# A change to a kernel

A Trainium2 kernel in raw Bass. Each change is traced through the code before it is run; then its result is given, and at the end why.

## The inputs

From the reference program:

~~~python
kernel_name = 'mk_dlrm_tower_d1_rec_r8_42eb0e'
~~~

The reference program's inputs, by name, type and shape:

~~~text
dense_ctx: float32 [512, 16]
ids: int32 [512, 39]
tbl_0: float32 [125000, 16]
tbl_1: float32 [12500, 16]
tbl_2: float32 [1250, 16]
tbl_3: float32 [1000, 16]
tbl_4: float32 [1250, 16]
tbl_5: float32 [1000, 16]
tbl_6: float32 [125000, 16]
tbl_7: float32 [1250, 16]
tbl_8: float32 [1250, 16]
tbl_9: float32 [125000, 16]
tbl_10: float32 [125000, 16]
tbl_11: float32 [12500, 16]
tbl_12: float32 [1250, 16]
tbl_13: float32 [125000, 16]
tbl_14: float32 [1000, 16]
tbl_15: float32 [125000, 16]
tbl_16: float32 [1250, 16]
tbl_17: float32 [1000, 16]
tbl_18: float32 [1250, 16]
tbl_19: float32 [1250, 16]
tbl_20: float32 [1000, 16]
tbl_21: float32 [1250, 16]
tbl_22: float32 [1000, 16]
tbl_23: float32 [125000, 16]
tbl_24: float32 [125000, 16]
tbl_25: float32 [1250, 16]
tbl_26: float32 [1250, 16]
tbl_27: float32 [125000, 16]
tbl_28: float32 [1000, 16]
tbl_29: float32 [125000, 16]
tbl_30: float32 [1250, 16]
tbl_31: float32 [1000, 16]
tbl_32: float32 [1250, 16]
tbl_33: float32 [1000, 16]
tbl_34: float32 [1250, 16]
tbl_35: float32 [125000, 16]
tbl_36: float32 [125000, 16]
tbl_37: float32 [1250, 16]
tbl_38: float32 [1250, 16]
W_top1: float32 [272, 512]
b_top1: float32 [512]
W_top2: float32 [512, 256]
b_top2: float32 [256]
W_top3: float32 [256, 1]
L0_rec_W0: float32 [1, 1521, 128]
L0_rec_W1: float32 [1, 4992, 128]
~~~

## The kernel

This version passes the check below. Parts that the changes do not touch are left out, as marked.

~~~python
from contextlib import ExitStack
import concourse.bass as bass
from concourse import mybir
F32 = mybir.dt.float32
BF16 = mybir.dt.bfloat16
F16 = mybir.dt.float16
F32R = mybir.dt.float32r
I32 = mybir.dt.int32
U8 = mybir.dt.uint8
ACT = mybir.ActivationFunctionType
ALU = mybir.AluOpType
B, M, D = 512, 39, 16
H = 128
CH = 128
NCH = B // CH
BB = 32
NB = CH // BB
GB = 8
NG = BB // GB
COLS = BB * D
P3 = 3 * M
PAIRS = M * (M + 1) // 2
NT = -(-PAIRS // 128)
FULL = NT - 1
LEFT = PAIRS - 128 * FULL
ROWS = [128] * FULL + [96]
DVE_ROUNDS = (1, 3, 5)
ACT_TO = [n - sum(m < n for m in DVE_ROUNDS) for n in range(NT + 1)]
DVE_TO = [n - ACT_TO[n] for n in range(NT + 1)]
LAG = 2
LAG1 = 4
LATE = (1, 3)
END = 32
G_AT = (3, 6)
MO = M + 1
QB = GB // 2
QC = MO * QB
HALF = D * QB
XBUFS = 3
K = NCH * NB
TILES = NT * K
RING = 4
RING2 = 8
HOT = 5
LATER = 4
DENSE, F1, F2 = 16, 512, 256
M1, M2 = F1 // 128, F2 // 128
SP = 125
VOCAB = [125000, 12500, 1250, 1000, 1250, 1000, 125000, 1250, 1250, 125000, 125000, 12500, 1250, 125000, 1000, 125000,
         1250, 1000, 1250, 1250, 1000, 1250, 1000, 125000, 125000, 1250, 1250, 125000, 1000, 125000, 1250, 1000, 1250,
         1000, 1250, 125000, 125000, 1250, 1250]
ORDER = [f for v in (1250, 1000) for f in range(M) if VOCAB[f] == v] + [f for f in range(M) if VOCAB[f] > 1250]
SETS = [(0, 8, 10), (8, 8, 10), (16, 9, 8)]
PAIRS_OF = [rows // 2 for _, _, rows in SETS]
E = 3 * 16
NS = 25
LOOKED = (3, 1, 1, 0)
PIECES = ((0, 16), (16, NS), (NS, M))
ACT_FIELDS = 5
def build_tower(nc, ids, tables, pair_w_a, pair_w_b, touches, select, w1, w_top1, w_dense, b_top1, w_top2, b_top2, w_top3,
                dense_t, ident_b, ident_f, own_row, ident_h, row_ids, small_tables, y):
    with ExitStack() as ctx:
        def sb(name, shape, dt=F32):
            return ctx.enter_context(nc.sbuf_tensor(name, shape, dt))
        def bank(name):
            return ctx.enter_context(nc.psum_tensor(name, [128, 512], F32))
        def sem(name):
            return ctx.enter_context(nc.semaphore(name))
# ... lines 69 to 83 left out
        wt2 = sb("wt2", [128, M1, F2])
        bt2 = sb("bt2", [128, M2])
        wt3 = sb("wt3", [128, M2])
        dense_sb = sb("dense_sb", [128, B])
        dense_h1 = sb("dense_h1", [128, M1, B - CH])
# ... lines 89 to 92 left out
        parts = sb("parts", [128, D, 3, M], BF16)
        x3 = sb("x3", [P3, 2, NB * NG * 2, D, QB], BF16)
        own = sb("own", [128, QB])
        xblk = sb("xblk", [128, XBUFS, NG, QB, MO])
        with ExitStack() as early:
            def sb_early(name, shape, dt=F32):
                return early.enter_context(nc.sbuf_tensor(name, shape, dt))
# ... lines 100 to 106 left out
            low_word = sb_early("low_word", [128, NS * D], I32)
            tab = [sb_early(f"tab{n}", [SP, w, rows, D]) for n, (_, w, rows) in enumerate(SETS)]
            tab_parts = [tab_parts0] + [sb_early(f"tab_parts{n}", [SP, *SETS[n][1:], 3, D], BF16) for n in (1, 2)]
            onehot = [sb_early(f"onehot{n}", [SP, PAIRS_OF[n], SETS[n][1], CH], BF16) for n in range(len(SETS))]
        prod = sb("prod", [128, RING, COLS])
        prod_hi = sb("prod_hi", [128, RING2, COLS], F32R)
        prod_lo = sb("prod_lo", [128, RING2, COLS], F32R)
        g_sb = sb("g_sb", [128, 2, MO, CH])
        x1h = sb("x1h", [H, COLS])
        x1_t = sb("x1_t", [128, NG * H])
        z2 = sb("z2", [128, CH])
        h1 = sb("h1", [128, M1, CH])
        h2 = sb("h2", [128, M2, CH])
        y_sb = sb("y_sb", [1, B])
        w1_sb = sb("w1_sb", [128, M, H])
        pair_bank = [bank("pair_bank0"), bank("pair_bank1")]
        turn_bank = bank("turn_bank")
        x1_bank = bank("x1_bank")
        x1_turn_bank = bank("x1_turn_bank")
        g_bank = [bank("g_bank0"), bank("g_bank1")]
        misc_bank = bank("misc_bank")
        h1_banks = ([turn_bank] * M1, [pair_bank[0], pair_bank[1], x1_bank, misc_bank])
        h2_banks = ([turn_bank] * M2, [turn_bank, g_bank[0]])
        y_bank = (turn_bank, g_bank[1])
        dense_bank = [x1_bank, x1_turn_bank, g_bank[0], g_bank[1]]
        id_bank = [turn_bank, x1_bank, g_bank[1], misc_bank]
        later_id_bank = [g_bank[0], x1_turn_bank]
        look_bank = [(pair_bank[0], pair_bank[1]), (g_bank[0], turn_bank), (x1_bank, g_bank[1])]
        ids_in = sem("ids_in")
        pair_w_in = sem("pair_w_in")
# ... lines 137 to 164 left out
        split_left = sem("split_left")
        split_mid = sem("split_mid")
        split_done = sem("split_done")
        turned = sem("turned")
        x3_a = sem("x3_a")
        x3_b = sem("x3_b")
        pair_sel = sem("pair_sel")
        sq_done = sem("sq_done")
        hi_act = sem("hi_act")
        hi_dve = sem("hi_dve")
        lo_done = sem("lo_done")
        pair_w_sum = sem("pair_w_sum")
        touched = sem("touched")
        pair_w_done = sem("pair_w_done")
        pair_w_split = sem("pair_w_split")
        own_in = sem("own_in")
        xt_done = sem("xt_done")
        xblk_ones = sem("xblk_ones")
        xblk_done = sem("xblk_done")
        l1_done = sem("l1_done")
        later_spread = sem("later_spread")
        later_ids_ok = sem("later_ids_ok")
        later_hot_done = sem("later_hot_done")
        later_row = sem("later_row")
        x1_kept = sem("x1_kept")
        x1_turned = sem("x1_turned")
        x1_done = sem("x1_done")
        g_mm = sem("g_mm")
        g_act = sem("g_act")
        g_dve = sem("g_dve")
        z2_mm = sem("z2_mm")
        z2_done = sem("z2_done")
        h1_mm = sem("h1_mm")
        h1_done = sem("h1_done")
        h2_mm = sem("h2_mm")
        h2_done = sem("h2_done")
        y_mm = sem("y_mm")
        y_kept = sem("y_kept")
        y_out = sem("y_out")
        def wait(eng, s, value):
            if value > 0:
                eng.wait_ge(s, value)
        def upper(ap):
            return ap.bitcast(BF16).rearrange("p (n two) -> p n two", two=2)[:, :, 1]
        def by_d(ap):
            return ap.rearrange("p (i d) -> p d i", d=D)
        def low_bytes(ap):
            return ap.rearrange("p f r d -> p (f r d)").bitcast(U8).rearrange(
                "p (n d four) -> p n four d", d=D, four=4)[:, :, 0:2, :]
        def pieces(c):
            return c + len(PIECES) + sum(late <= c for late in LATE)
        def wait_whole(eng, c, f1):
            if LOOKED[c]:
                eng.wait_ge(words_done, lookups(c) if c or f1 == M else sum(f + w <= f1 for f, w, _ in SETS))
            if c in LATE:
                eng.wait_ge(gathered[c], 16 * (END - first_gathered(c)))
                if f1 == M:
                    eng.wait_ge(gathered_end[c], 16 * (M - END))
            elif f1 == M:
                eng.wait_ge(gathered[c], gathers(c))
        def piece(c, f1):
            return [end for _, end in PIECES].index(f1) + 1 if c == 0 else pieces(c) - (f1 < M)
        def rows_before(n):
            return sum(PAIRS_OF[:n])
        def halved(bank):
            return bank[0:SP, :].bitcast(F16)
        def bank_fields(n):
            w = SETS[n][1]
            m = -(-w // 2)
            return (look_bank[n][0], 0, m), (look_bank[n][1], m, w - m)
        def looked_rows(bank, fields, row):
            return bank[:, 0:fields * 2 * E].rearrange("b (f r e) -> b f r e", r=2, e=E)[:, :, row, :]
        def picks(c, part):
            return len(SETS) + 2 * (c - 1) + part + 1
        def first_gathered(c):
            return (0, 8, 16, NS)[LOOKED[c]]
        def lookups(c):
            return sum(LOOKED[:c + 1])
        def gathers(c):
            return 16 * (M - first_gathered(c))
        def block_rows(k):
            return x3[:, k // NB % 2, k % NB * NG * 2:(k % NB + 1) * NG * 2, :, :].rearrange("p g d b -> p (g d b)")
        def hi(n):
            return prod_hi[0:ROWS[n % NT], n % RING2, :]
        def lo(n):
            return prod_lo[:, n % RING2, :] if n % NT < FULL else prod_hi[32:64, n % RING2, :]
        def g_cols(k, pair, half):
            b0 = (k % NB) * BB + pair * 2 * GB
            return g_sb[:, k // NB % 2, :, b0:b0 + 2 * GB].rearrange("p i (g h b) -> p i g h b", g=2, b=QB)[:, :, :, half, :]
        def g_bank_cols(half):
            return g_bank[half][:, 0:2 * QC].rearrange("p (g b i) -> p i g b", g=2, b=QB)
        block = ctx.enter_context(nc.Block())
        @block.sync
        def _(sp):
            sp.dma_start(ids_sb[:, :], ids).then_inc(ids_in, 16)
            sp.dma_start(eye_h[:, :], ident_h).then_inc(eye_in, 16)
            sp.dma_start(row_id[:, :, :], row_ids).then_inc(row_id_in, 16)
            sp.dma_start(own[:, :], own_row).then_inc(own_in, 16)
            for n, (f0, w, rows) in enumerate(SETS):
                for at in (slice(0, 112), slice(112, SP)):
                    sp.dma_start(tab[n][at, :, :, :], small_tables[n][at]).then_inc(tab_in[n], 16)
            sp.dma_start(idb[:, :], ident_b).then_inc(small_in, 16)
            sp.wait_ge(onehot_done, PAIRS_OF[0])
            sp.dma_start(wa[:, :, :], pair_w_a).then_inc(pair_w_in, 16)
            sp.dma_start(wb[:, :, :], pair_w_b).then_inc(pair_w_in, 16)
            sp.dma_start(touch[:, :, :], touches).then_inc(pair_w_in, 16)
            sp.dma_start(sel[:, :, :], select).then_inc(small_in, 16)
            sp.dma_start(wtd[:, :], w_dense).then_inc(dense_in, 16)
            sp.dma_start(dense_sb[:, :], dense_t).then_inc(dense_in, 16)
            sp.wait_ge(gathered[0], gathers(0))
            sp.dma_start(idf[:, :], ident_f).then_inc(idf_in, 16)
            for k in range(3):
                sp.wait_ge(xblk_done, k + 1)
                if k == 0:
                    sp.wait_ge(touched, 1)
                    sp.wait_ge(looked_up, len(SETS))
                    sp.wait_ge(pair_w_sum, 1)
                    sp.dma_start(w1_sb[:, :, :], w1.rearrange("(i j) h -> j i h", i=M)).then_inc(w1_in, 16)
                if k == 1:
                    sp.dma_start(wt1[:, :, :], w_top1.rearrange("(k p) n -> p k n", p=128)).then_inc(mlp_in, 16)
                    sp.dma_start(bt1[:, :], b_top1).then_inc(mlp_in, 16)
                if k == 2:
                    sp.dma_start(wt2[:, :, :], w_top2.rearrange("(k p) n -> p k n", p=128)).then_inc(mlp_in, 16)
                    sp.dma_start(bt2[:, :], b_top2).then_inc(mlp_in, 16)
                    sp.dma_start(wt3[:, :], w_top3).then_inc(mlp_in, 16)
            sp.wait_ge(y_kept, NCH)
            sp.dma_start(y, y_sb[:, :]).then_inc(y_out, 16)
            sp.wait_ge(y_out, 16)
        @block.gpsimd
        def _(pool):
            pool.wait_ge(ids_in, 16)
            for c in range(NCH):
                for f in range(first_gathered(c), M):
                    at = (c * M + f) * D
                    pool.indirect_dma_start(
                        out=emb[:, at:at + D], out_offset=None, in_=tables[f],
                        in_offset=bass.IndirectOffsetOnAxis(ap=ids_sb[:, c * M + f:c * M + f + 1], axis=0),
                    ).then_inc(gathered_end[c] if c in LATE and f >= END else gathered[c], 16)
        @block.tensor
        def _(pe):
            def turn(c, half, to):
                pe.wait_ge(split_first_done, pieces(c))
                pe.wait_ge(split_mid, pieces(c))
                pe.wait_ge(split_done, pieces(c))
                out = to[0:P3, :].bitcast(BF16).rearrange("p (d b) -> p d b", b=CH)
                for d in range(D // 2):
                    mm = pe.transpose(out[:, d, :], parts[:, half * D // 2 + d, :, :].rearrange("b q i -> b (q i)"),
                                      idb[:, :])
                mm.then_inc(turned, 1)
            def select_pair(n):
                k, t = divmod(n, NT)
                if n % (NT * NB) == 0:
                    pe.wait_ge(x3_a, k // NB + 1)
                    pe.wait_ge(x3_b, k // NB + 1)
                wait(pe, sq_done, n - 1)
                pe.matmul(pair_bank[n % 2][0:ROWS[t], :], sel[:, t, 0:ROWS[t]], block_rows(k),
                          start=True, stop=True).then_inc(pair_sel, 1)
            def turn_x(k):
                wait(pe, xblk_done, k)
                pe.wait_ge(x3_b, k // NB + 1)
                for g in range(NG):
                    mm = pe.matmul(misc_bank[:, g * MO:g * MO + M], block_rows(k)[:, g * H:(g + 1) * H],
                                   sel[:, 0, 0:M], start=True, stop=True)
                mm.then_inc(xt_done, 1)
            def layer1(n):
                k, t = divmod(n, NT)
                pe.wait_ge(lo_done, n + 1)
                if t == 0:
                    wait(pe, x1_kept, k)
                p = slice(0, ROWS[t])
                mm = pe.matmul(x1_bank[:, :], pair_w_hi[p, t, :], hi(n), start=(t == 0), stop=(t == FULL))
                if t < FULL:
                    pe.matmul(x1_bank[:, :], pair_w_hi[p, t, :], lo(n), start=False, stop=False)
                    mm = pe.matmul(x1_bank[:, :], pair_w_lo[p, t, :], hi(n), start=False, stop=False)
                mm.then_inc(l1_done, 1)
            def turn_x1(k):
                pe.wait_ge(x1_kept, k + 1)
                wait(pe, x1_done, k)
                c, j = divmod(k, NB)
                if j < 2 and c + 1 < NCH and LOOKED[c + 1]:
                    pe.wait_ge(picked, picks(c + 1, j))
                for g in range(NG):
                    mm = pe.transpose(x1_turn_bank[:, g * H:(g + 1) * H], x1h[:, g * 128:(g + 1) * 128], idf[:, :])
                mm.then_inc(x1_turned, 1)
            def contract_d(k, pair):
                if k == 0:
                    pe.wait_ge(dense_act, 2)
                if pair == 0:
                    pe.wait_ge(x1_done, k + 1)
                    pe.wait_ge(xblk_done, k + 1)
                wait(pe, g_act, 2 * k + pair)
                wait(pe, g_dve, 2 * k + pair)
                for at in range(2):
                    g = 2 * pair + at
                    for half in range(2):
                        rows = slice(half * HALF, (half + 1) * HALF)
                        mm = pe.matmul(g_bank[half][:, at * QC:(at + 1) * QC], x1_t[rows, g * H:(g + 1) * H],
                                       xblk[rows, k % XBUFS, g, :, :].rearrange("p b i -> p (b i)"), start=True, stop=True)
                mm.then_inc(g_mm, 1)
            def look_up_later(c, part, r0, r1):
                for r in range(r0, r1):
                    at = HOT * (2 * (c - 1) + part) + r
                    pe.wait_ge(later_hot_done, at + 1)
                    for f in range(LATER):
                        rows = tab_parts0[:, LATER * part + f, 2 * r:2 * r + 2, :, :]
                        mm = pe.matmul(x1_turn_bank[:, f * 2 * E:(f + 1) * 2 * E], later_hot[:, r, f, :],
                                       rows.rearrange("p r q d -> p (r q d)"), start=(r == 0 and f == 0),
                                       stop=(r == HOT - 1 and f == LATER - 1))
                    mm.then_inc(later_row, 1)
            def layer2(c, i0, i1):
                if i0 == 0:
                    pe.wait_ge(g_act, 2 * NB * (c + 1))
                    pe.wait_ge(g_dve, 2 * NB * (c + 1))
                    wait(pe, y_kept, c)
                for i in range(i0, i1):
                    mm = pe.matmul(turn_bank[:, 0:CH], w1_sb[:, i, :], g_sb[:, c % 2, i, :], start=(i == 0), stop=(i == M - 1))
                if i1 == M:
                    mm.then_inc(z2_mm, 1)
            def columns(banks, m):
                return banks[m][:, m * CH:(m + 1) * CH]
            def h1_part(c, m, part, last=False):
                cols = slice(m * 128, (m + 1) * 128)
                w, rows = ((wtd[:, cols], dense_sb[:, c * CH:(c + 1) * CH]), (wt1[:, 0, cols], g_sb[:, c % 2, M, :]),
                           (wt1[:, 1, cols], z2[:, :]))[part]
                return pe.matmul(columns(h1_banks[last], m), w, rows, start=(part == (not last)), stop=(part == 2))
            def dense_part(m):
                pe.matmul(dense_bank[m][:, 0:B - CH], wtd[:, m * 128:(m + 1) * 128], dense_sb[:, 0:B - CH], start=True,
                          stop=True).then_inc(dense_mm, 1)
            def mlp1(c):
                pe.wait_ge(z2_done, c + 1)
                for m in range(M1):
                    for part in (1, 2):
                        mm = h1_part(c, m, part)
                    mm.then_inc(h1_mm, 1)
            def last_mlp1():
                for m in range(M1):
                    h1_part(NCH - 1, m, 1, True)
                pe.wait_ge(z2_done, NCH)
                for m in range(M1):
                    h1_part(NCH - 1, m, 2, True).then_inc(h1_mm, 1)
            def mlp2(c, last=False):
                if not last:
                    pe.wait_ge(h1_done, M1 * (c + 1))
                for m in range(M2):
                    for q in range(M1):
                        if last and m == 0:
                            pe.wait_ge(h1_done, M1 * c + q + 1)
                        mm = pe.matmul(columns(h2_banks[last], m), wt2[:, q, m * 128:(m + 1) * 128], h1[:, q, :],
                                       start=(q == 0), stop=(q == M1 - 1))
                    mm.then_inc(h2_mm, 1)
            def mlp3(c, last=False):
                if not last:
                    pe.wait_ge(h2_done, M2 * (c + 1))
                for q in range(M2):
                    if last:
                        pe.wait_ge(h2_done, M2 * c + q + 1)
                    mm = pe.matmul(y_bank[last][0:1, 0:CH], wt3[:, q:q + 1], h2[:, q, :], start=(q == 0),
                                   stop=(q == M2 - 1))
                mm.then_inc(y_mm, 1)
            def step(n):
                c, j, t = n // (NT * NB), n // NT % NB, n % NT
# ... lines 426 to 428 left out
                if late and t == 0:
# ... lines 430 to 435 left out
                    layer1(m + 2)
                if n < TILES:
                    select_pair(n)
                if m >= 0 and (not late or t >= LAG1):
                    layer1(m)
                if late and t == 2:
                    layer1(m + 1)
                if t == 0 and n < TILES:
                    turn_x(n // NT)
                if u == 0 and k >= 1:
                    turn_x1(k - 1)
                if u in G_AT and k >= 1:
                    contract_d(k - 1, G_AT.index(u))
                if n >= TILES:
                    return
                if j in (1, 2) and t < 3 and c + 1 < NCH and LOOKED[c + 1]:
                    if t == 0:
                        wait(pe, x1_done, (n // NT - 1))
                    look_up_later(c + 1, j - 1, 2 * t, min(2 * t + 2, HOT))
                if j == 2 and c >= 1:
# ... lines 456 to 472 left out
            for f in range(NS):
                mm = pe.transpose(halved(id_bank[f // 8])[:, f % 8 * CH:(f % 8 + 1) * CH],
                                  half_h[:, 0, f:f + 1].to_broadcast([128, SP]), eye_h[:, :])
                if f % 8 == 7 or f == NS - 1:
                    mm.then_inc(id_spread, 1)
                if f == 7:
                    for c in range(1, NCH - 1):
                        for later in range(8):
                            mm = pe.transpose(halved(later_id_bank[c - 1])[:, later * CH:(later + 1) * CH],
                                              half_h[:, c, later:later + 1].to_broadcast([128, SP]), eye_h[:, :])
                        mm.then_inc(later_spread, 1)
            for n in range(len(SETS)):
                pe.wait_ge(tab_hi, n + 1)
# ... lines 486 to 491 left out
                for r in range(PAIRS_OF[n]):
                    pe.wait_ge(onehot_done, rows_before(n) + r + 1)
                    for bank, first, fields in bank_fields(n):
                        for f in range(fields):
                            rows = tab_parts[n][:, first + f, 2 * r:2 * r + 2, :, :]
                            mm = pe.matmul(bank[:, f * 2 * E:(f + 1) * 2 * E], onehot[n][:, r, first + f, :],
                                           rows.rearrange("p r q d -> p (r q d)"), start=(r == 0 and f == 0),
                                           stop=(r == PAIRS_OF[n] - 1 and f == fields - 1))
                mm.then_inc(looked_up, 1)
            pe.wait_ge(later_ids_ok, NCH - 2)
            pe.wait_ge(pair_w_in, 48)
            for w_pair in (wa, wb):
                for t in range(NT):
                    mm = pe.matmul(x1_turn_bank[0:M, 0:H], touch[0:ROWS[t], t, :], w_pair[0:ROWS[t], t, :],
                                   start=(w_pair is wa and t == 0), stop=(w_pair is wb and t == NT - 1))
            mm.then_inc(touched, 1)
            pe.wait_ge(small_in, 32)
            pe.wait_ge(picked, len(SETS))
# ... lines 510 to 527 left out
            pe.wait_ge(mlp_in, 16 * 5)
            for n in range(NB * NT, TILES):
                step(n)
            step(TILES)
            step(TILES + 1)
            mlp1(NCH - 2)
            step(TILES + 2)
            step(TILES + 3)
            mlp2(NCH - 2)
            turn_x1(K - 1)
            mlp3(NCH - 2)
            pe.wait_ge(xblk_done, K)
            for m in range(M1):
                h1_part(NCH - 1, m, 0, True)
            for pair in range(2):
                contract_d(K - 1, pair)
            layer2(NCH - 1, 0, M)
            last_mlp1()
# ... lines 546 to 548 left out
        def _(dve):
            def split_rest(c, f0=0, f1=M):
                fields = slice(f0 * D, f1 * D)
                wait_whole(dve, c, f1)
                wait(dve, split_mid, pieces(c - 1) if c else 0)
                x = emb[:, c * M * D + f0 * D:c * M * D + f1 * D]
                dve.tensor_tensor(rest[:, fields], x, upper(x), ALU.subtract).then_inc(split_left, 1)
            def split_lo(c, f0=0, f1=M):
                fields = slice(f0 * D, f1 * D)
                dve.wait_ge(split_left, piece(c, f1))
                wait(dve, turned, 2 * c)
                dve.tensor_tensor(parts[:, :, 2, f0:f1], by_d(rest[:, fields]), by_d(upper(rest[:, fields])),
                                  ALU.subtract).then_inc(split_done, 1)
            def halve_ids():
                dve.wait_ge(ids_in, 16)
                small = ids_sb[:, :].rearrange("b (c f) -> b c f", c=NCH)[:, :, 0:NS]
                dve.tensor_scalar(half_i[:, :, :], small, 1, None, ALU.logical_shift_right).then_inc(ids_halved, 1)
                dve.wait_ge(ids_halved, 1)
                dve.tensor_copy(half_h[:, :, :], half_i[:, :, :]).then_inc(half_ok, 1)
                dve.tensor_scalar(odd[:, :, :], small, 1, None, ALU.bitwise_and).then_inc(odd_ok, 1)
            def one_hot(n):
                w = SETS[n][1]
                dve.wait_ge(id_spread, n + 1 if w == 8 else n + 2)
                for r in range(PAIRS_OF[n]):
                    for f0 in range(0, w, 8):
                        f1 = min(f0 + 8, w)
                        last = dve.tensor_scalar(onehot[n][:, r, f0:f1, :].rearrange("p w b -> p (w b)"),
                                                 halved(id_bank[n + f0 // 8])[:, 0:(f1 - f0) * CH], row_id[:, n, r:r + 1],
                                                 None, ALU.is_equal)
                    last.then_inc(onehot_done, 1)
            def keep_low_rest():
                dve.wait_ge(tab_in[2], 32)
                dve.tensor_copy(tab_parts[2][:, ACT_FIELDS:, :, 1:3, :].rearrange("p f r q d -> p (f r) q d"),
                                low_bytes(tab[2][:, ACT_FIELDS:, :, :])).then_inc(tab_low_rest, 1)
            def pick(n):
                dve.wait_ge(odd_ok, 1)
                dve.wait_ge(looked_ok, n + 1)
                for bank, first, fields in bank_fields(n):
                    f0 = SETS[n][0] + first
                    last = dve.copy_predicated(looked[:, f0:f0 + fields, :, :].rearrange("b f q d -> b f (q d)"),
                                               odd[:, 0, f0:f0 + fields].unsqueeze(2).to_broadcast([128, fields, E]),
                                               looked_rows(bank, fields, 1))
                last.then_inc(picked, 1)
            def pick_later(c, part):
                dve.wait_ge(looked_ok, picks(c, part))
                f0 = LATER * part
                dve.copy_predicated(later_looked[:, f0:f0 + LATER, :, :].rearrange("b f q d -> b f (q d)"),
                                    odd[:, c, f0:f0 + LATER].unsqueeze(2).to_broadcast([128, LATER, E]),
                                    looked_rows(x1_turn_bank, LATER, 1)).then_inc(picked, 1)
            def words(n, c=0):
                f0, w, _ = SETS[n]
                done = lookups(c - 1) + n + 1 if c else n + 1
                dve.wait_ge(picked, picks(c, 1) if c else n + 1)
                low, words_in = (later_low[:, :], later_looked) if c else (low_word[:, f0 * D:(f0 + w) * D],
                                                                           looked[:, f0:f0 + w, :, :])
                dve.scalar_tensor_tensor(low.rearrange("b (f d) -> b f d", d=D), words_in[:, :, 2, :], 256.0,
                                         words_in[:, :, 1, :], ALU.mult, ALU.add).then_inc(low_ok, 1)
                dve.wait_ge(low_ok, done)
                at = (c * M + f0) * D
                dve.tensor_tensor(emb[:, at:at + w * D].bitcast(I32).rearrange("b (f d) -> b f d", d=D),
                                  words_in[:, :, 0, :].bitcast(I32), low.rearrange("b (f d) -> b f d", d=D),
                                  ALU.bitwise_or).then_inc(words_done, 1)
            def keep_turned(c, to):
                dve.wait_ge(turned, 2 * c + 1)
                dve.tensor_copy(x3[:, c % 2, :, 0:D // 2, :].rearrange("p g d b -> p d g b"),
                                to[0:P3, :].bitcast(BF16).rearrange("p (d g b) -> p d g b", g=NB * NG * 2,
                                                                    b=QB)).then_inc(x3_a, 1)
            def later_one_hot(c, part, r):
                at = HOT * (2 * (c - 1) + part) + r
                dve.wait_ge(later_ids_ok, c)
                wait(dve, later_row, at + 1 - HOT)
                dve.tensor_scalar(later_hot[:, r, :, :].rearrange("p w b -> p (w b)"),
                                  later_ids[:, c - 1, LATER * part:LATER * (part + 1), :].rearrange("p w b -> p (w b)"),
                                  row_id[:, 0, r:r + 1], None, ALU.is_equal).then_inc(later_hot_done, 1)
            def round_hi(n):
                k, t = divmod(n, NT)
                dve.wait_ge(sq_done, n + 1)
                wait(dve, l1_done, n + 1 - RING2)
                dve.tensor_copy(hi(n), prod[0:ROWS[t], n % RING, :]).then_inc(hi_dve, 1)
            def take_lo(n):
                k, t = divmod(n, NT)
                if t in DVE_ROUNDS:
                    dve.wait_ge(hi_dve, len(DVE_ROUNDS) * k + DVE_TO[t + 1])
                else:
                    dve.wait_ge(hi_act, (NT - len(DVE_ROUNDS)) * k + ACT_TO[t + 1])
                wait(dve, l1_done, n + 1 - RING2)
                rows = slice(0, 128) if t < FULL else slice(32, 64)
                dve.tensor_tensor(lo(n), prod[rows, n % RING, :], prod_hi[rows, n % RING2, :],
                                  ALU.subtract).then_inc(lo_done, 1)
            def tile(n):
                if n < TILES + 1 and (n - 1) % NT in DVE_ROUNDS:
                    round_hi(n - 1)
                if LAG <= n < TILES + LAG and not (n % (NT * NB) == 0 and n // (NT * NB) in LATE):
                    take_lo(n - LAG)
            def spread_x(k):
                dve.wait_ge(xt_done, k + 1)
                wait(dve, g_mm, 2 * (k - XBUFS + 1))
                x_turned = misc_bank[:, 0:NG * MO].rearrange("p (g i) -> p g i", g=NG)[:, :, 0:M]
                dve.tensor_tensor(xblk[:, k % XBUFS, :, :, 0:M], x_turned.unsqueeze(2).to_broadcast([128, NG, QB, M]),
                                  own[:, :].unsqueeze(1).unsqueeze(3).to_broadcast([128, NG, QB, M]),
                                  ALU.mult).then_inc(xblk_done, 1)
            def keep_g(k, pair):
                dve.wait_ge(g_mm, 2 * k + pair + 1)
                dve.tensor_copy(g_cols(k, pair, 1), g_bank_cols(1)).then_inc(g_dve, 1)
            def relu1(c, last=False):
                if not last:
                    dve.wait_ge(dense_act, 2)
                    dve.wait_ge(h1_mm, M1 * (c + 1))
                    for m in range(M1):
                        dve.scalar_tensor_tensor(h1[:, m, :], h1_banks[0][m][:, m * CH:(m + 1) * CH], bt1[:, m:m + 1],
                                                 dense_h1[:, m, c * CH:(c + 1) * CH], ALU.add, ALU.add).then_inc(h1_sum, 1)
                    dve.wait_ge(h1_sum, M1 * (c + 1))
                    for m in range(M1):
                        dve.tensor_scalar(h1[:, m, :], h1[:, m, :], 0.0, None, ALU.max).then_inc(h1_done, 1)
                    return
                for m in range(M1):
                    dve.wait_ge(h1_mm, M1 * c + (m + 1 if last else M1))
                    dve.tensor_scalar(h1[:, m, :], h1_banks[last][m][:, m * CH:(m + 1) * CH], bt1[:, m:m + 1], 0.0,
                                      ALU.add, ALU.max).then_inc(h1_done, 1)
            def step(n):
                c, j, t = n // (NT * NB), n // NT % NB, n % NT
                k = n // NT
                late = j == 3 and c + 1 in LATE
                splits = j == 3 and c + 1 < NCH and not late
                looks = c + 1 < NCH and LOOKED[c + 1]
                if c in LATE and j == 0 and t == 0:
                    keep_turned(c, pair_bank[n % 2])
                if t == 1 and splits:
                    spread_x(k)
                    split_lo(c + 1)
                tile(n)
# ... lines 680 to 710 left out
            dve.tensor_copy(xblk[:, :, :, :, M].rearrange("p a g b -> p (a g) b"),
                            own[:, :].unsqueeze(1).to_broadcast([128, XBUFS * NG, QB])).then_inc(xblk_ones, 1)
            keep_low_rest()
            dve.wait_ge(pair_w_in, 48)
# ... lines 715 to 721 left out
            split_lo(0, *PIECES[0])
            split_rest(0, *PIECES[1])
            split_lo(0, *PIECES[1])
            split_rest(0, *PIECES[2])
            split_lo(0, *PIECES[2])
            dve.wait_ge(pair_w_sum, 1)
            dve.wait_ge(touched, 1)
            dve.tensor_tensor(pair_w[0:M, 0, :], pair_w[0:M, 0, :], x1_turn_bank[0:M, 0:H],
                              ALU.subtract).then_inc(pair_w_done, 1)
            keep_turned(0, turn_bank)
            dve.wait_ge(pair_w_split, 1)
            dve.scalar_tensor_tensor(pair_w_lo[:, :, :], pair_w[:, 0:FULL, :], 0.5, pair_w_hi[:, 0:FULL, :], ALU.mult,
                                     ALU.subtract)
            dve.scalar_tensor_tensor(pair_w_hi[64:96, FULL, :], pair_w[64:96, FULL, :], 0.5, pair_w_hi[64:96, FULL, :],
                                     ALU.mult, ALU.subtract).then_inc(pair_w_split, 1)
            for m in range(2):
                dve.wait_ge(dense_mm, m + 1)
                dve.tensor_copy(dense_h1[:, m, :], dense_bank[m][:, 0:B - CH]).then_inc(dense_dve, 1)
            for n in range(NB * NT):
                step(n)
            dve.wait_ge(mlp_in, 16 * 5)
            for n in range(NB * NT, TILES):
                step(n)
            tile(TILES)
            tile(TILES + 1)
            keep_g(K - 2, 0)
            relu1(NCH - 2)
            keep_g(K - 2, 1)
            keep_g(K - 1, 0)
            keep_g(K - 1, 1)
            relu1(NCH - 1, True)
        @block.scalar
        def _(act):
            def keep_turned(c):
                act.wait_ge(turned, 2 * c + 2)
                act.activation(x3[:, c % 2, :, D // 2:D, :].rearrange("p g d b -> p d g b"),
                               misc_bank[0:P3, :].bitcast(BF16).rearrange("p (d g b) -> p d g b", g=NB * NG * 2, b=QB),
                               ACT.Copy).then_inc(x3_b, 1)
            def split_first(c, f0=0, f1=M):
                wait_whole(act, c, f1)
                wait(act, turned, 2 * c)
                act.activation(parts[:, :, 0, f0:f1],
                               by_d(upper(emb[:, c * M * D + f0 * D:c * M * D + f1 * D])), ACT.Copy).then_inc(split_first_done, 1)
            def split_second(c, f0=0, f1=M):
                act.wait_ge(split_left, piece(c, f1))
                wait(act, turned, 2 * c)
                act.activation(parts[:, :, 1, f0:f1],
                               by_d(upper(rest[:, f0 * D:f1 * D])), ACT.Copy).then_inc(split_mid, 1)
            def square(n):
                t = n % NT
                act.wait_ge(pair_sel, n + 1)
                wait(act, lo_done, n + 1 - RING)
                act.activation(prod[0:ROWS[t], n % RING, :], pair_bank[n % 2][0:ROWS[t], :], ACT.Square).then_inc(sq_done, 1)
            def round_hi(n):
                act.wait_ge(sq_done, n + 1)
                wait(act, l1_done, n + 1 - RING2)
                act.activation(hi(n), prod[0:ROWS[n % NT], n % RING, :], ACT.Copy).then_inc(hi_act, 1)
            def tile(n):
                if n < TILES:
                    square(n)
                if n >= 1 and (n - 1) % NT not in DVE_ROUNDS:
                    round_hi(n - 1)
            def keep_x1h(k):
                act.wait_ge(l1_done, NT * (k + 1))
                wait(act, x1_turned, k)
                act.activation(x1h[:, :], x1_bank[:, :], ACT.Copy).then_inc(x1_kept, 1)
            def keep_x1(k):
                act.wait_ge(x1_turned, k + 1)
                wait(act, g_mm, 2 * k)
                act.activation(x1_t[:, :], x1_turn_bank[:, :], ACT.Copy).then_inc(x1_done, 1)
            def keep_g(k, pair):
                act.wait_ge(g_mm, 2 * k + pair + 1)
                act.activation(g_cols(k, pair, 0), g_bank_cols(0), ACT.Copy).then_inc(g_act, 1)
            def keep_z2(c):
                act.wait_ge(z2_mm, c + 1)
                act.activation(z2[:, :], turn_bank[:, 0:CH], ACT.Copy).then_inc(z2_done, 1)
            def relu2(c, last=False):
                for m in range(M2):
                    act.wait_ge(h2_mm, M2 * c + (m + 1 if last else M2))
                    act.activation(h2[:, m, :], h2_banks[last][m][:, m * CH:(m + 1) * CH], ACT.Relu,
                                   bias=bt2[:, m:m + 1]).then_inc(h2_done, 1)
            def keep_y(c, last=False):
                act.wait_ge(y_mm, c + 1)
                act.activation(y_sb[:, c * CH:(c + 1) * CH], y_bank[last][0:1, 0:CH], ACT.Copy).then_inc(y_kept, 1)
            def step(n):
                c, j, t = n // (NT * NB), n // NT % NB, n % NT
                k = n // NT
                late = j == 3 and c + 1 in LATE
                splits = j == 3 and c + 1 < NCH and not late
                looks = c + 1 < NCH and LOOKED[c + 1]
                if t == 0 and j == 0 and c >= 2:
                    keep_z2(c - 2)
                if c in LATE and j == 0 and t == 0:
                    keep_turned(c)
                tile(n)
                if t == 0 and splits:
                    split_second(c + 1)
                if t == 3 and k >= 1:
                    keep_x1h(k - 1)
                if t == 1 and k >= 2:
# ... lines 822 to 843 left out
            def keep_dense(m):
                act.wait_ge(dense_mm, m + 1)
                act.activation(dense_h1[:, m, :], dense_bank[m][:, 0:B - CH], ACT.Copy).then_inc(dense_act, 1)
            def keep_table(n):
                act.wait_ge(tab_in[n], 32)
                f, r = SETS[n][1:]
                act.activation(tab_parts[n][:, :, :, 0, :].rearrange("p f r d -> p (f r) d"),
                               upper(tab[n][:, :, :, :].rearrange("p f r d -> p (f r d)")).rearrange("p (n d) -> p n d", d=D),
                               ACT.Copy).then_inc(tab_hi, 1)
                mine = slice(0, f if n < 2 else ACT_FIELDS)
                act.activation(tab_parts[n][:, mine, :, 1:3, :].rearrange("p f r q d -> p (f r) q d"),
                               low_bytes(tab[n][:, mine, :, :]), ACT.Copy).then_inc(tab_low, 1)
            def keep_looked_up(n):
                act.wait_ge(looked_up, n + 1)
                for bank, first, fields in bank_fields(n):
                    f0 = SETS[n][0] + first
                    last = act.activation(looked[:, f0:f0 + fields, :, :].rearrange("b f q d -> b f (q d)"),
                                          looked_rows(bank, fields, 0), ACT.Copy)
                last.then_inc(looked_ok, 1)
            def keep_looked_later(c, part):
                act.wait_ge(later_row, HOT * (2 * (c - 1) + part + 1))
                f0 = LATER * part
                act.activation(later_looked[:, f0:f0 + LATER, :, :].rearrange("b f q d -> b f (q d)"),
                               looked_rows(x1_turn_bank, LATER, 0), ACT.Copy).then_inc(looked_ok, 1)
            def keep_later_ids():
                for c in range(1, NCH - 1):
                    act.wait_ge(later_spread, c)
                    act.activation(later_ids[:, c - 1, :, :].rearrange("p w b -> p (w b)"), halved(later_id_bank[c - 1]),
                                   ACT.Copy).then_inc(later_ids_ok, 1)
            keep_later_ids()
            keep_table(0)
# ... lines 875 to 882 left out
            act.wait_ge(pair_w_done, 1)
            act.activation(pair_w_hi[:, :, :], pair_w[:, :, :], ACT.Copy, scale=0.5).then_inc(pair_w_split, 1)
            keep_turned(0)
            for n in range(LAG1):
# ... lines 887 to 892 left out
            act.wait_ge(mlp_in, 16 * 5)
            for n in range(NB * NT, TILES):
                step(n)
            tile(TILES)
            keep_z2(NCH - 2)
            keep_g(K - 2, 0)
# ... lines 899 to 908 left out
def kernel(**inputs):
# ... lines 910 to 915 left out
    def give(name, a):
        arrays[name] = np.ascontiguousarray(a)
        args.append(nc.dram_tensor(name, arrays[name].shape, mybir.dt.from_np(arrays[name].dtype),
                                   kind="ExternalInput").ap())
        return args.pop()
    x = {n: np.asarray(a) for n, a in inputs.items()}
    by_field = x["ids"][:, ORDER]
    ids = give("ids", by_field.reshape(NCH, CH, M).transpose(1, 0, 2).reshape(CH, NCH * M))
    tables = [give(f"tbl_{f}", x[f"tbl_{f}"]) for f in ORDER]
    small_tables = [give(f"small_{n}", np.stack([x[f"tbl_{f}"].reshape(SP, rows, D) for f in ORDER[f0:f0 + w]], axis=1))
                    for n, (f0, w, rows) in enumerate(SETS)]
    row_ids = np.zeros((SP, len(SETS), max(PAIRS_OF)), np.float32)
    for n, pairs in enumerate(PAIRS_OF):
# ... lines 929 to 932 left out
    at = np.array(ORDER)
# ... lines 934 to 963 left out
    own_row = give("own_row", np.tile(np.eye(QB, dtype=np.float32), (128 // QB, 1)))
    y = nc.dram_tensor("y", (1, B), F32, kind="ExternalOutput").ap()
# ... lines 966 to 970 left out
~~~

## The check

Each version is built for the chip and then run in the instruction-level simulator with its race detector on. The run must end, and the outputs must be finite and agree with the reference within bounds. A version can fail by a data race, a semaphore race, a deadlock, NaN or inf, wrong values, a read of memory that it has not written, or a refusal by the build. The simulator fills memory that was never written with NaN and refuses most reads of bytes that still belong to an earlier tile. The race detector takes semaphore waits and drains, with what follows from them, as order. Queue order serves between TensorE's matmuls and transposes, except in the row-tile case below; on another engine it does not order a compute instruction's write after an earlier compute instruction's read, whatever the distance. It also counts as data races, when nothing orders them, two engines on one PSUM bank and 32-partition quadrant, reads included; two matmuls from different row tiles of one tiling mode into one bank and quadrant; and two Pool instructions in which different Q7 cores both read or both write the same 16 partitions, the cores being counted from each operand's start partition. A wait on an engine's compute instruction covers its earlier compute instructions. Most reads of SBUF or PSUM bytes last written under another tensor's name are refused, padding included.

## Change 1, to the kernel above

~~~diff
--- before.py
+++ after.py
@@ -189,6 +189,8 @@
         x1_kept = sem("x1_kept")
         x1_turned = sem("x1_turned")
         x1_done = sem("x1_done")
+        x1_kept_dve = sem("x1_kept_dve")
+        x1_done_dve = sem("x1_done_dve")
         g_mm = sem("g_mm")
         g_act = sem("g_act")
         g_dve = sem("g_dve")
@@ -251,8 +253,12 @@
         def g_cols(k, pair, half):
             b0 = (k % NB) * BB + pair * 2 * GB
             return g_sb[:, k // NB % 2, :, b0:b0 + 2 * GB].rearrange("p i (g h b) -> p i g h b", g=2, b=QB)[:, :, :, half, :]
-        def g_bank_cols(half):
-            return g_bank[half][:, 0:2 * QC].rearrange("p (g b i) -> p i g b", g=2, b=QB)
+        def g_out(k, pair, half):
+            if k == K - 1 and pair == 1:
+                return x1_turn_bank[:, 0:2 * QC] if half else turn_bank[:, 512 - 2 * QC:512]
+            return g_bank[half][:, 0:2 * QC]
+        def g_bank_cols(k, pair, half):
+            return g_out(k, pair, half).rearrange("p (g b i) -> p i g b", g=2, b=QB)
         block = ctx.enter_context(nc.Block())
         @block.sync
         def _(sp):
@@ -344,6 +350,8 @@
                 if j < 2 and c + 1 < NCH and LOOKED[c + 1]:
                     pe.wait_ge(picked, picks(c + 1, j))
                 for g in range(NG):
+                    if k == K - 1 and g == NG // 2:
+                        pe.wait_ge(x1_kept_dve, 1)
                     mm = pe.transpose(x1_turn_bank[:, g * H:(g + 1) * H], x1h[:, g * 128:(g + 1) * 128], idf[:, :])
                 mm.then_inc(x1_turned, 1)
             def contract_d(k, pair):
@@ -352,13 +360,17 @@
                 if pair == 0:
                     pe.wait_ge(x1_done, k + 1)
                     pe.wait_ge(xblk_done, k + 1)
-                wait(pe, g_act, 2 * k + pair)
-                wait(pe, g_dve, 2 * k + pair)
+                if k == K - 1 and pair == 1:
+                    pe.wait_ge(x1_done_dve, 1)
+                    pe.wait_ge(h2_done, M2 * (NCH - 1))
+                else:
+                    wait(pe, g_act, 2 * k + pair)
+                    wait(pe, g_dve, 2 * k + pair)
                 for at in range(2):
                     g = 2 * pair + at
                     for half in range(2):
                         rows = slice(half * HALF, (half + 1) * HALF)
-                        mm = pe.matmul(g_bank[half][:, at * QC:(at + 1) * QC], x1_t[rows, g * H:(g + 1) * H],
+                        mm = pe.matmul(g_out(k, pair, half)[:, at * QC:(at + 1) * QC], x1_t[rows, g * H:(g + 1) * H],
                                        xblk[rows, k % XBUFS, g, :, :].rearrange("p b i -> p (b i)"), start=True, stop=True)
                 mm.then_inc(g_mm, 1)
             def look_up_later(c, part, r0, r1):
@@ -649,7 +661,7 @@
                                   ALU.mult).then_inc(xblk_done, 1)
             def keep_g(k, pair):
                 dve.wait_ge(g_mm, 2 * k + pair + 1)
-                dve.tensor_copy(g_cols(k, pair, 1), g_bank_cols(1)).then_inc(g_dve, 1)
+                dve.tensor_copy(g_cols(k, pair, 1), g_bank_cols(k, pair, 1)).then_inc(g_dve, 1)
             def relu1(c, last=False):
                 if not last:
                     dve.wait_ge(dense_act, 2)
@@ -746,7 +758,13 @@
             tile(TILES + 1)
             keep_g(K - 2, 0)
             relu1(NCH - 2)
+            dve.wait_ge(l1_done, TILES)
+            dve.wait_ge(x1_turned, K - 1)
+            dve.tensor_copy(x1h[:, COLS // 2:], x1_bank[:, COLS // 2:]).then_inc(x1_kept_dve, 1)
             keep_g(K - 2, 1)
+            dve.wait_ge(x1_turned, K)
+            dve.wait_ge(g_mm, 2 * (K - 1))
+            dve.tensor_copy(x1_t[:, NG * H // 2:], x1_turn_bank[:, NG * H // 2:]).then_inc(x1_done_dve, 1)
             keep_g(K - 1, 0)
             keep_g(K - 1, 1)
             relu1(NCH - 1, True)
@@ -784,14 +802,16 @@
             def keep_x1h(k):
                 act.wait_ge(l1_done, NT * (k + 1))
                 wait(act, x1_turned, k)
-                act.activation(x1h[:, :], x1_bank[:, :], ACT.Copy).then_inc(x1_kept, 1)
+                mine = slice(0, COLS // 2 if k == K - 1 else COLS)
+                act.activation(x1h[:, mine], x1_bank[:, mine], ACT.Copy).then_inc(x1_kept, 1)
             def keep_x1(k):
                 act.wait_ge(x1_turned, k + 1)
                 wait(act, g_mm, 2 * k)
-                act.activation(x1_t[:, :], x1_turn_bank[:, :], ACT.Copy).then_inc(x1_done, 1)
+                mine = slice(0, NG * H // 2 if k == K - 1 else NG * H)
+                act.activation(x1_t[:, mine], x1_turn_bank[:, mine], ACT.Copy).then_inc(x1_done, 1)
             def keep_g(k, pair):
                 act.wait_ge(g_mm, 2 * k + pair + 1)
-                act.activation(g_cols(k, pair, 0), g_bank_cols(0), ACT.Copy).then_inc(g_act, 1)
+                act.activation(g_cols(k, pair, 0), g_bank_cols(k, pair, 0), ACT.Copy).then_inc(g_act, 1)
             def keep_z2(c):
                 act.wait_ge(z2_mm, c + 1)
                 act.activation(z2[:, :], turn_bank[:, 0:CH], ACT.Copy).then_inc(z2_done, 1)
~~~

### Trace

1. The hunks in order, with K=16, NT=7, TILES=112, NG=4, H=128, COLS=512, QC=160:
- Two new semaphores, `x1_kept_dve` and `x1_done_dve`.
- `g_out` replaces the fixed `g_bank[half]`. For k=15, pair 1 it gives `x1_turn_bank[:, 0:320]` (half 1) or `turn_bank[:, 192:512]` (half 0).
- `turn_x1(15)` waits for `x1_kept_dve` before g=2.
- `contract_d(15, 1)` waits on `x1_done_dve` and `h2_done` 6 instead of `g_act`/`g_dve` 31, and writes to `g_out`.
- DVE `keep_g` reads through `g_bank_cols(k, pair, 1)`.
- The DVE tail gains a copy `x1_bank[:, 256:512]` to `x1h[:, 256:]` and a copy `x1_turn_bank[:, 256:512]` to `x1_t[:, 256:]`.
- ACT `keep_x1h(15)` and `keep_x1(15)` shrink to columns 0:256, and ACT `keep_g` follows `g_bank_cols`.

2. Semaphores. Each new one has one increment, by one DVE instruction, and one PE wait at value 1: `pe.wait_ge(x1_kept_dve, 1)` inside `k == K - 1 and g == NG // 2`, and `pe.wait_ge(x1_done_dve, 1)` for pair 1. No clear and no second incrementer exists, so a wait cannot be met by a different increment.

3. Coverage of `x1h`. For k=15 ACT writes 0:256 and DVE writes 256:512. Transposes g=0,1 read 0:256 after `pe.wait_ge(x1_kept, k + 1)`; g=2,3 read 256:512 after the new wait. Are the earlier readers of `x1h` done before the DVE write? They are the transposes of k=14, and `dve.wait_ge(x1_turned, K - 1)` is 15, the increment of `turn_x1(14)`. Closed: every byte is written before it is read.

4. Coverage of `x1_t`. Pair 0 reads g=0,1, columns 0:256, after `x1_done` 16. Pair 1 reads 256:512 after `x1_done_dve`. The DVE write waits for `g_mm` 30, so both contractions of k=14 have read the old bytes. Closed.

5. Is there a cycle of waits? DVE `l1_done` 112 comes from PE layer1(111), issued before `turn_x1(15)`. `relu1(NCH - 2)` waits for `mlp1`, issued after step(TILES+1), and gives the `h1_done` that `mlp2` needs. The first DVE copy then needs only `l1_done` 112 and `x1_turned` 15. `keep_g(14, 1)` needs `g_mm` 30. The PE contraction for it waits on `g_dve` 29, given by `keep_g(14, 0)`, which stands before. The second copy needs `x1_turned` 16, whose PE side needs `x1_kept` 16 and `x1_kept_dve` 1, both earlier. `contract_d(15, 0)` waits for `g_dve` 30, from `keep_g(14, 1)`. Pair 1 waits for `x1_done_dve`, which precedes `keep_g(15, 0)`. The exact place of `contract_d(14, …)` and the ACT tail are partly left out; no cycle shows in the printed lines.

6. Bank access at the first split. DVE reads `x1_bank[:, COLS // 2:]`, and ACT reads `x1_bank[:, mine]` with mine=0:256. One tensor from `bank("x1_bank")` is [128, 512] F32, 2 KiB per partition, one bank; both reads span all four quadrants. Disjoint columns do not help: the Trainium skill's PSUM page says ScalarE and VectorE reads of one bank and quadrant collide even at disjoint columns, and the check counts such pairs, reads included. What orders the two?

7. Order with the DVE read first. The ACT read must precede `x1_kept` 16, which `turn_x1(15)` waits for. For ACT to follow the DVE copy, a wait before `keep_x1h(15)` would have to depend on that copy. Its own waits are `l1_done` 112 and `x1_turned` 15. Only PE waits on `x1_kept_dve`, inside `turn_x1(15)` after the `x1_kept` wait. The next DVE increments after the copy are `g_dve` 30, waited by `contract_d(15, 0)`, which also needs `x1_done` 16. The left-out ACT tail lines are unchanged by the diff, so they cannot name the new semaphore, and no unchanged wait that can be met before `turn_x1(15)` depends on the copy.

8. Order with the ACT read first. The DVE copy's own waits are `l1_done` 112 and `x1_turned` 15, and those before it in its queue include `h1_mm` 12 from `mlp1(2)`, `dense_act` 2, and `g_mm` 29. None needs `x1_kept` 16; `mlp1(2)` and layer1(111) are issued before `turn_x1(15)`, and layer1(111) is the very work both readers wait for. So nothing orders the two reads in either direction. Both become ready on `l1_done` 112, and this is an unordered bank pair on every schedule as far as the semaphore order goes.

9. The second split. DVE reads `x1_turn_bank[:, 256:]` after `x1_turned` 16 and `g_mm` 30; ACT `keep_x1(15)` reads `x1_turn_bank[:, 0:256]` after the same two. DVE increments `x1_done_dve`, ACT increments `x1_done`; neither waits on the other. A second pair of the same kind, on the same four quadrants.

10. The moved output of pair 1. `x1_turn_bank[:, 0:320]` is written after `x1_done_dve`, and after `x1_done` 16 through pair 0, so both readers are finished. `turn_bank[:, 192:512]` overlaps h2 columns 0:256; `h2_done` 6 covers `relu2(2)`. `mlp3(2)` writes `turn_bank[0:1, 0:128]`, and ACT `keep_y(2)` reads it in the same bank and quadrant 0. `pe.wait_ge(y_kept)` stands only in `layer2`, after the contraction. Whether `keep_y(2)` precedes `keep_x1(15)` on ACT is left out, so this stays open. The later `layer2(3)` waits on `g_act` 32 and `g_dve` 32, so its write to `turn_bank` follows the ACT read of the new columns.

11. Legality. DVE copies from PSUM to SBUF, F32, 256 columns, are legal, and the matmul outputs of 160 columns stay inside one bank (192+320=512). `h1_part(3, 2, 0, True)` writes `x1_bank` only after `turn_x1(15)` waited for both halves to be kept. No space grows.

12. Weighing: values, coverage and waits hold. The fault met first is the pair of unordered reads of `x1_bank` by ScalarE and VectorE (steps 6 to 8), certain from printed waits; the `x1_turn_bank` pair of step 9 follows, and the `keep_y` question is only possible. The forecast is that the race detector reports a PSUM bank conflict.

Verdict before the run: it fails with a data race (chance of passing: 4 in 100).

### Result

The version failed with a data race.

~~~text
PsumBankConflict: PSUM bank conflict (core 0): DVE READ(x1_bank) and the earlier Activation READ(x1_bank) both use PSUM bank 3, partitions 0-31, and nothing orders them: the earlier instruction is Activation instruction #286 and engine DVE is only synchronized with Activation instructions through #284.
Prior Instruction I-3787 : ACT Activation wait:S[x1_turned]>=15 out=[dt.float32@x1h_set:[[512, 128], [1, 256]]] in=[dt.float32@x1_bank_set:[[512, 128], [1, 256]], 0, 1, 0] func=ActivationFunctionType.Copy  update:S[x1_kept]++1
Current Instruction I-2989 : DVE TensorCopy wait:S[x1_turned]>=15 out=[dt.float32@x1h_set+256:[[512, 128], [1, 256]]] in=[dt.float32@x1_bank_set+256:[[512, 128], [1, 256]]]  update:S[x1_kept_dve]++1
~~~

## Trying a fix

Steps 6 to 8 found this: ACT #286 is `keep_x1h(15)`, the DVE `TensorCopy` is the new `x1_bank` copy, and synchronization through #284 stops short. Waiting on `x1_kept` orders them; waiting on `x1_done` mends step 9, and `y_kept` closes step 10's open question.

~~~diff
--- before.py
+++ after.py
@@ -363,5 +363,5 @@
                 if k == K - 1 and pair == 1:
                     pe.wait_ge(x1_done_dve, 1)
-                    pe.wait_ge(h2_done, M2 * (NCH - 1))
+                    pe.wait_ge(y_kept, NCH - 1)
                 else:
                     wait(pe, g_act, 2 * k + pair)
@@ -759,9 +759,9 @@
             keep_g(K - 2, 0)
             relu1(NCH - 2)
-            dve.wait_ge(l1_done, TILES)
+            dve.wait_ge(x1_kept, K)
             dve.wait_ge(x1_turned, K - 1)
             dve.tensor_copy(x1h[:, COLS // 2:], x1_bank[:, COLS // 2:]).then_inc(x1_kept_dve, 1)
             keep_g(K - 2, 1)
-            dve.wait_ge(x1_turned, K)
+            dve.wait_ge(x1_done, K)
             dve.wait_ge(g_mm, 2 * (K - 1))
             dve.tensor_copy(x1_t[:, NG * H // 2:], x1_turn_bank[:, NG * H // 2:]).then_inc(x1_done_dve, 1)
~~~

Each DVE half copy now follows ACT's read of the same bank, and ACT's own waits carry the order after the matmuls. `y_kept` 3 implies `h2_done` 6 through `mlp3(2)`. No printed wait closes a cycle. The main risk is the left-out ACT tail: `keep_y(2)` must stand before `keep_g(15, 1)`, which is likely. Splits, moved outputs and memory totals stay unchanged, so passing is probable. Chance of passing: 88 in 100.

The patched version passed the check.

The pass confirms that the two `x1_bank` reads are ordered and that no deadlock came, though the patched version was not run on a chip. It cures the fault: VectorE's copies follow ScalarE's. Given up is the overlap of each copy pair; the column split and moved outputs stay. The forecast's "likely" placed `keep_y(2)` by left-out lines. The `x1_done` and `y_kept` hunks were not tested alone, so their need is not proven.

## Why change 1 failed

The deciding rule is that two engines on one PSUM bank and quadrant need an order, reads included. The check and the Trainium skill's PSUM page both state it. Before the change, ScalarE alone copied `x1_bank` to `x1h` and `x1_turn_bank` to `x1_t`, all columns in one activation, so neither copy had a partner on VectorE.

A chip would be harmed if the reads overlap (not run): the page measured ScalarE and VectorE reads together raising `PSUM_COLLISION`, with readers mostly getting wrong data.

The trace in hindsight. The forecast of a data race was right, and steps 6 to 8 decided it; those steps hold.

The second pair, in step 9, was not named by the message. The same rule makes it likely, and the patched version orders it with the wait for `x1_done` 16.

Step 10's doubt over `keep_y(2)` rested on left-out ACT lines, and neither result settles whether there was a race. The patched version closes it with `pe.wait_ge(y_kept, NCH - 1)`, a value of 3. Its pass shows that this wait can be met before the last contraction. Steps 5 and 7 also leaned on a partly left-out ACT tail, without harm to the finding.

To carry over. When a PSUM evacuation is split by columns between ScalarE and VectorE, check that waits, direct or through other engines, order any two of their reads that share a bank and a 32-partition quadrant: disjoint columns and read-only access do not separate them, while different banks or different quadrants do.
